# A change to a kernel

A Trainium2 kernel in Tile. Each change is traced through the code before it is run; then its result is given, and at the end why.

## The inputs

From the reference program:

~~~python
kernel_name = 'mk_conv_preact_d2_conv_nhwc32_4b165c'
def setup_inputs(seed: int = 0):
    np.random.seed(seed)
    _w = jnp.asarray
    def _rec_inputs():
        import jax
        import jax.numpy as jnp
        _gk = jax.random.key(seed)
        x = -0.0002928 + 1 * jax.random.normal(jax.random.fold_in(_gk, 1), (16, 256, 32, 32), jnp.float32)
        return x
    x = _rec_inputs()
    def _L0_conv_setup():
        import jax, jax.numpy as jnp
        import numpy as np
        B, C, W, H = (16, 256, 32, 32)
        HEADS = 4
        key = jax.random.key(seed)
        ks = jax.random.split(key, 9)
        d = C // HEADS
        return {'x': jax.random.normal(ks[0], (B, C, W, H), jnp.float32), 'Wq': jax.random.normal(ks[1], (C, C), jnp.float32) * 0.05, 'bq': jax.random.normal(ks[2], (C,), jnp.float32) * 0.05, 'Wk': jax.random.normal(ks[3], (C, C), jnp.float32) * 0.05, 'bk': jax.random.normal(ks[4], (C,), jnp.float32) * 0.05, 'Wv': jax.random.normal(ks[5], (C, C), jnp.float32) * 0.05, 'bv': jax.random.normal(ks[6], (C,), jnp.float32) * 0.05, 'rel_h': jax.random.normal(ks[7], (1, HEADS, d, 1, H), jnp.float32), 'rel_w': jax.random.normal(ks[8], (1, HEADS, d, W, 1), jnp.float32)}
    _L0_conv_all = _L0_conv_setup()
    _L0_conv_in = {k: v for k, v in _L0_conv_all.items() if k in ('Wq', 'bq', 'Wk', 'bk', 'Wv', 'bv', 'rel_h', 'rel_w', )}
    del _L0_conv_all
    def _L1_conv_setup():
        import jax, jax.numpy as jnp
        import numpy as np
        B, C, W, H = (16, 256, 32, 32)
        HEADS = 4
        key = jax.random.key(seed)
        ks = jax.random.split(key, 9)
        d = C // HEADS
        return {'x': jax.random.normal(ks[0], (B, C, W, H), jnp.float32), 'Wq': jax.random.normal(ks[1], (C, C), jnp.float32) * 0.05, 'bq': jax.random.normal(ks[2], (C,), jnp.float32) * 0.05, 'Wk': jax.random.normal(ks[3], (C, C), jnp.float32) * 0.05, 'bk': jax.random.normal(ks[4], (C,), jnp.float32) * 0.05, 'Wv': jax.random.normal(ks[5], (C, C), jnp.float32) * 0.05, 'bv': jax.random.normal(ks[6], (C,), jnp.float32) * 0.05, 'rel_h': jax.random.normal(ks[7], (1, HEADS, d, 1, H), jnp.float32), 'rel_w': jax.random.normal(ks[8], (1, HEADS, d, W, 1), jnp.float32)}
    _L1_conv_all = _L1_conv_setup()
    _L1_conv_in = {k: v for k, v in _L1_conv_all.items() if k in ('Wq', 'bq', 'Wk', 'bk', 'Wv', 'bv', 'rel_h', 'rel_w', )}
    del _L1_conv_all
    return {
        "x": x,
        "L0_conv_Wq": _L0_conv_in["Wq"],
        "L0_conv_bq": _L0_conv_in["bq"],
        "L0_conv_Wk": _L0_conv_in["Wk"],
        "L0_conv_bk": _L0_conv_in["bk"],
        "L0_conv_Wv": _L0_conv_in["Wv"],
        "L0_conv_bv": _L0_conv_in["bv"],
        "L0_conv_rel_h": _L0_conv_in["rel_h"],
        "L0_conv_rel_w": _L0_conv_in["rel_w"],
        "L1_conv_Wq": _L1_conv_in["Wq"],
        "L1_conv_bq": _L1_conv_in["bq"],
        "L1_conv_Wk": _L1_conv_in["Wk"],
        "L1_conv_bk": _L1_conv_in["bk"],
        "L1_conv_Wv": _L1_conv_in["Wv"],
        "L1_conv_bv": _L1_conv_in["bv"],
        "L1_conv_rel_h": _L1_conv_in["rel_h"],
        "L1_conv_rel_w": _L1_conv_in["rel_w"],
    }
~~~

## The kernel

This version passes the check below. Parts that the changes do not touch are left out, as marked.

~~~python
from contextlib import ExitStack
from itertools import chain
import concourse.bass as bass
import concourse.tile as tile
from concourse import mybir
from concourse.masks import make_identity
from concourse._compat import with_exitstack
F32 = mybir.dt.float32
F32R = mybir.dt.float32r
I32 = mybir.dt.int32
# ... lines 11 to 16 stand in the diff
EPS = 1e-5
SHIFT = 36.0
DEN_LO = 1e-22
DEN_HI = 1e24
class Shape:
    def __init__(self, x, layers):
        self.B, self.C, self.W, self.H = x.shape
        self.N = self.W * self.H
        self.NL = len(layers)
        self.HEADS = layers[0]["rel_h"].shape[1]
        self.D = self.C // self.HEADS
        self.CC = self.C // P
        self.NT = self.N // P
        self.NH = self.N // HALF
        self.GT = self.H // G
        self.COUNT = self.C * self.W * self.GT
        assert (self.D, self.CC, self.NT, self.NH, self.NL) == (64, 2, 8, 2, 2)
def flat(ap):
    return ap.rearrange("p w h -> p (w h)")
# ... lines 36 to 42 stand in the diff
    )
    NL = sh.NL
    Q = NT // 2
    XH = HALF // H
    xpool = ctx.enter_context(tc.tile_pool(name="xpool", bufs=5))
    gnpool = ctx.enter_context(tc.tile_pool(name="gnpool", bufs=2))
    small = ctx.enter_context(tc.tile_pool(name="small", bufs=2))
    kqpool = ctx.enter_context(tc.tile_pool(name="kqpool", bufs=2))
    vpool = ctx.enter_context(tc.tile_pool(name="vpool", bufs=2))
    ppool = ctx.enter_context(tc.tile_pool(name="ppool", bufs=12))
    apool = ctx.enter_context(tc.tile_pool(name="apool", bufs=3))
# ... lines 54 to 60 stand in the diff
        xt[b] = xpool.tile([P, CC, N], F32, tag="x", name=f"x_{b}")
        for cc in range(CC):
            nc.sync.dma_start(xt[b][:, cc, :], flat(x[b, cc * P : (cc + 1) * P]))
    def load_raw(name, parts):
        raw = ppool.tile([P, 2, HALF], F32, tag="p", name=name)
        for a, (l, part) in enumerate(parts):
            nc.sync.dma_start(
                raw[:, a, :].rearrange("p (oc c) -> p oc c", c=C),
# ... lines 69 to 76 stand in the diff
                    nc.tensor.transpose(
                        ps[:, a, cc * C + oc * P : cc * C + (oc + 1) * P],
                        raw[:, a, oc * C + cc * P : oc * C + (cc + 1) * P],
                        W.ident,
                    )
        for a, (l, part) in enumerate(parts):
            w = {"Wq": W.wq, "Wk": W.wk, "Wv": W.wv}[part][l]
            nc.scalar.copy(w.rearrange("p a c -> p (a c)"), ps[:, a, :])
    units = [(b, 0) for b in range(3)]
    for b in range(3, B):
        units += [(b - 3, 1), (b, 0)]
# ... lines 88 to 95 stand in the diff
    def grouped(t, g):
        return t.rearrange("p c (w g t) -> p g (c w) t", g=G, t=GT)[:, g]
    def of_group(u, g, func, into, **bias):
        junk = small.tile([P, CC * sh.W, GT], F32, tag="junk", name=f"junk_{u}_{g}")
        nc.scalar.activation(
            junk, grouped(xt[units[u][0]], g), func, accum_out=into[:, g : g + 1], **bias
        )
    def norm_sums(u, gs):
        if u not in reds:
# ... lines 105 to 112 stand in the diff
        for h in range(2):
            nc.tensor.matmul(
                pm[h * D : (h + 1) * D, :], W.avg[:, :D], red,
                start=False, stop=True, skip_group_check=True,
            )
    def norm_mean(u, pm):
        mean_of_rows(pm, reds.pop(u))
        negs[u] = small.tile([P, G], F32, tag="neg", name=f"neg_{u}")
        nc.scalar.mul(negs[u], pm, -1.0)
        sums[u] = small.tile([P, G], F32, tag="sum", name=f"sum_{u}")
    def norm_squares(u, gs):
        for g in gs:
            of_group(u, g, AF.Square, sums[u], bias=negs[u][:, g : g + 1])
    def norm_var(u, pm):
        mean_of_rows(pm, sums.pop(u))
        var = small.tile([P, G], F32, tag="var", name=f"var_{u}")
        nc.scalar.activation(var, pm, AF.Identity, bias=W.eps)
        rstd = small.tile([P, G], F32, tag="rstd", name=f"rstd_{u}")
        nc.gpsimd.tensor_tensor(rstd, var, W.mhalf[:, :G], ALU.pow)
        shift = small.tile([P, G], F32, tag="nshift", name=f"nshift_{u}")
        nc.gpsimd.tensor_tensor(shift, negs.pop(u), rstd, ALU.mult)
        rss[u] = (rstd, shift)
        xns[u] = gnpool.tile([P, CC, N], F32, tag="gn", name=f"xn_{u}")
    def norm_apply(u, gs):
        rstd, shift = rss[u]
        for g in gs:
            nc.scalar.activation(
                grouped(xns[u], g),
                grouped(xt[units[u][0]], g),
                AF.Identity,
# ... lines 143 to 208 stand in the diff
            ab[:, :, H + half * XH : H + (half + 1) * XH]
            .unsqueeze(3)
            .to_broadcast([P, 2, XH, H]),
            ALU.add,
        )
        seeds[blk, j] = ps
    def scores(blk, j):
        u, pr, half = blk
        ps = seeds.pop((blk, j))
        for h in range(2):
            hs = slice(h * D, (h + 1) * D)
            nc.tensor.matmul(
                ps[:, h, :],
                ks[u, pr][hs, j * P : (j + 1) * P],
                qs[u, pr][hs, half * HALF : (half + 1) * HALF],
                start=False,
                stop=True,
                skip_group_check=True,
            )
        p = ppool.tile([P, 2, HALF], F32, tag="p", name=f"p_{u}_{pr}_{half}_{j}")
        nc.scalar.activation(p, ps, AF.Exp, bias=W.shift)
        probs[blk, j] = p
    def add_up(blk, j):
        u, pr, half = blk
        if j == 0:
            return
        if j == 1:
            accs[blk] = apool.tile([P, 2, HALF], F32, tag="acc", name=f"acc_{u}_{pr}_{half}")
            nc.vector.tensor_tensor(accs[blk], probs[blk, 0], probs[blk, 1], ALU.add)
        else:
            nc.vector.tensor_tensor(accs[blk], accs[blk], probs[blk, j], ALU.add)
    def attend(blk, po, js):
        u, pr, half = blk
        for j in js:
            p = probs[blk, j]
            for h in range(2):
                c0 = pr * P + h * D
                nc.tensor.matmul(
                    po[h * D : (h + 1) * D, :],
                    vts[u][:, j, c0 : c0 + D],
                    p[:, h, :],
                    start=(j == 0),
                    stop=(j == NT - 1),
                )
    index, rdens, dens = {}, {}, {}
    def sums_of_p(two, pd):
        R = P // 4
        for x, blk in enumerate(two):
            acc = accs.pop(blk)
            for h in range(2):
                r0 = (2 * x + h) * R
                nc.tensor.matmul(
                    pd[r0 : r0 + R, :], W.ones[:, :R], acc[:, h, :],
                    start=True, stop=True, tile_position=(0, r0),
                )
# ... lines 264 to 385 stand in the diff
    load_x(0)
    raw0 = load_raw("raw0", [(0, "Wq"), (0, "Wk")])
    W.load_rest(nc.scalar, 0)
    raw1 = load_raw("raw1", [(0, "Wv"), (1, "Wv")])
    load_x(1)
    raw2 = load_raw("raw2", [(1, "Wq"), (1, "Wk")])
    load_x(2)
    W.load_rest(nc.sync, 1)
    def by_group(t, g0=0, g1=G):
        return t.rearrange("p c (w g t) -> p (c w) g t", g=G, t=GT)[:, :, g0:g1, :]
    def spread(t, g0=0, g1=G):
        return (
            t[:, g0:g1].unsqueeze(1).unsqueeze(3).to_broadcast([P, CC * sh.W, g1 - g0, GT])
        )
    def reduced(u):
        red = small.tile([P, CC, G], F32, tag="first_red", name=f"first_red_{u}")
        for cc in range(CC):
            nc.vector.tensor_reduce(
                red[:, cc, :],
                xt[units[u][0]][:, cc, :].rearrange("p (w g t) -> p g w t", g=G, t=GT),
                AX.XY,
                ALU.add,
            )
        return red
    def first_mean(u, pm, red):
        for cc in range(CC):
            nc.tensor.matmul(pm, W.avg, red[:, cc, :], start=(cc == 0), stop=(cc == CC - 1))
        negs[u] = small.tile([P, G], F32, tag="neg", name=f"neg_{u}")
        nc.scalar.mul(negs[u], pm, -1.0)
        sums[u] = small.tile([P, G], F32, tag="sum", name=f"sum_{u}")
        xns[u] = gnpool.tile([P, CC, N], F32, tag="gn", name=f"xn_{u}")
    def centred(u, g0, g1):
        nc.vector.tensor_tensor(
            by_group(xns[u], g0, g1),
            by_group(xt[units[u][0]], g0, g1),
            spread(negs[u], g0, g1),
            ALU.add,
        )
    def first_var(u, pm, red):
        nc.tensor.matmul(pm, W.avg, red, start=True, stop=True)
        var = small.tile([P, G], F32, tag="var", name=f"var_{u}")
        nc.vector.tensor_scalar(var, pm, EPS, None, ALU.add)
        rstd = small.tile([P, G], F32, tag="rstd", name=f"rstd_{u}")
        nc.gpsimd.tensor_tensor(rstd, var, W.mhalf[:, :G], ALU.pow)
        shift = small.tile([P, G], F32, tag="nshift", name=f"nshift_{u}")
# ... lines 431 to 439 stand in the diff
    sq = ppool.tile([P, 2, HALF], F32, tag="p", name="first_sq_0")
    sq = sq.rearrange("p a n -> p (a n)")[:, : CC * sh.W * (G - G1) * GT].rearrange(
        "p (w g t) -> p w g t", g=G - G1, t=GT
    )
    nc.vector.tensor_tensor(sq, by_group(xns[0], G1), by_group(xns[0], G1), ALU.mult)
    nc.vector.tensor_reduce(
# ... lines 446 to 452 stand in the diff
    norm_apply(0, range(G2))
# ... lines 454 to 461 stand in the diff
        sq = ppool.tile([P, 2, HALF], F32, tag="p", name=f"first_sq_1{cc}")
        sq = sq.rearrange("p a n -> p (a n)")
        nc.vector.tensor_tensor(sq, xns[1][:, cc, :], xns[1][:, cc, :], ALU.mult)
        nc.vector.tensor_reduce(
# ... lines 466 to 481 stand in the diff
    C, H, N, CC, NT, NH, D, GT, HEADS = (
        sh.C, sh.H, sh.N, sh.CC, sh.NT, sh.NH, sh.D, sh.GT, sh.HEADS
    )
    one = ctx.enter_context(tc.tile_pool(name="g_one", bufs=1))
    gn = ctx.enter_context(tc.tile_pool(name="g_gn", bufs=2))
    work = ctx.enter_context(tc.tile_pool(name="g_work", bufs=2))
    pp = ctx.enter_context(tc.tile_pool(name="g_p", bufs=5))
    ps2 = ctx.enter_context(tc.tile_pool(name="g_ps", bufs=2, space=bass.MemoryType.PSUM))
    ps1 = ctx.enter_context(tc.tile_pool(name="g_pt", bufs=2, space=bass.MemoryType.PSUM))
    pso = ctx.enter_context(tc.tile_pool(name="g_po", bufs=2, space=bass.MemoryType.PSUM))
    rel = []
    for l, lw in enumerate(layers):
        rel_l = one.tile([P, CC, N], F32, tag=f"rel{l}", name=f"g_rel{l}")
        for hd in range(HEADS):
            r0, pr = (hd % 2) * D, hd // 2
            rh = work.tile([P, H], F32, tag="rh", name=f"g_rh{l}{hd}")
            rw = work.tile([P, sh.W], F32, tag="rw", name=f"g_rw{l}{hd}")
            nc.sync.dma_start(rh[r0 : r0 + D], lw["rel_h"][0, hd].rearrange("d x y -> d (x y)"))
            nc.sync.dma_start(rw[r0 : r0 + D], lw["rel_w"][0, hd].rearrange("d x y -> d (x y)"))
            nc.vector.tensor_tensor(
                rel_l[r0 : r0 + D, pr, :].rearrange("p (w y) -> p w y", y=H),
                rh[r0 : r0 + D].unsqueeze(1).to_broadcast([D, sh.W, H]),
                rw[r0 : r0 + D].unsqueeze(2).to_broadcast([D, sh.W, H]),
                ALU.add,
            )
        rel.append(rel_l)
    def group_mean(src, name):
        red = work.tile([P, CC, G], F32, tag="red", name=f"g_red{name}")
        for cc in range(CC):
            nc.vector.tensor_reduce(
                red[:, cc, :],
                src[:, cc, :].rearrange("p (w g t) -> p g w t", g=G, t=GT),
                AX.XY,
                ALU.add,
            )
        pm = ps1.tile([P, HALF], F32, tag="t", name=f"g_pm{name}")
        for cc in range(CC):
            nc.tensor.matmul(
                pm[:, :G], W.avg, red[:, cc, :], start=(cc == 0), stop=(cc == CC - 1)
            )
        return pm[:, :G].unsqueeze(2).to_broadcast([P, G, GT])
    def per_column(t):
        return t.unsqueeze(1).to_broadcast([P, CC * sh.W, H])
    def layer(xb, l):
        pm = group_mean(xb, f"m{l}")
        mean = work.tile([P, H], F32, tag="mean", name=f"g_mean{l}")
        nc.vector.tensor_copy(mean.rearrange("p (g t) -> p g t", t=GT), pm)
        xc = gn.tile([P, CC, N], F32, tag="gn", name=f"g_xc{l}")
        nc.gpsimd.tensor_tensor(rows(xc, H), rows(xb, H), per_column(mean), ALU.subtract)
        sq = gn.tile([P, CC, N], F32, tag="gn", name=f"g_sq{l}")
        nc.gpsimd.tensor_tensor(sq, xc, xc, ALU.mult)
        pv = group_mean(sq, f"v{l}")
        var = work.tile([P, H], F32, tag="var", name=f"g_var{l}")
        nc.vector.tensor_scalar(
            var.rearrange("p (g t) -> p g t", t=GT), pv, EPS, None, ALU.add
        )
        rstd = work.tile([P, H], F32, tag="rstd", name=f"g_rstd{l}")
        nc.gpsimd.tensor_tensor(rstd, var, W.mhalf, ALU.pow)
        nc.gpsimd.tensor_tensor(rows(xc, H), rows(xc, H), per_column(rstd), ALU.mult)
        vt = one.tile([P, NT, C], F32, tag="v", name=f"g_v{l}")
        for t in range(NT):
            pt = ps1.tile([P, HALF], F32, tag="t", name=f"g_pv{l}{t}")
            for cc in range(CC):
                nc.tensor.matmul(
                    pt[:, :C],
                    xc[:, cc, t * P : (t + 1) * P],
                    W.wv[l][:, cc, :],
# ... lines 549 to 551 left out
            nc.scalar.copy(vt[:, t, :], pt[:, :C])
        kq = {}
        for pr in range(CC):
            for which, w, bias in (("k", W.wk, W.bk), ("q", W.wq, W.bq)):
                pk = ps2.tile([P, NH, HALF], F32, tag="s", name=f"g_p{which}{l}{pr}")
                for nh in range(NH):
                    for cc in range(CC):
                        nc.tensor.matmul(
                            pk[:, nh, :],
                            w[l][:, cc, pr * P : (pr + 1) * P],
                            xc[:, cc, nh * HALF : (nh + 1) * HALF],
# ... lines 563 to 565 left out
                t = one.tile([P, N], F32, tag=f"{which}{pr}", name=f"g_{which}{l}{pr}")
                nc.scalar.activation(
                    t.rearrange("p (a n) -> p a n", a=NH),
                    pk,
# ... lines 570 to 572 left out
                kq[which, pr] = t
        for hd in range(HEADS):
            for half in range(NH):
                block(xb, l, hd, half, kq, vt)
    def block(xb, l, hd, half, kq, vt):
        r0, pr = (hd % 2) * D, hd // 2
        rs = slice(r0, r0 + D)
        name = f"{l}_{hd}_{half}"
        ps_ = []
        for s in range(HALF // P):
            i0 = half * HALF + s * P
            ps = ps2.tile([P, NH, HALF], F32, tag="s", name=f"g_ps{name}_{s}")
            for nh in range(NH):
                jc = slice(nh * HALF, (nh + 1) * HALF)
                nc.tensor.matmul(
                    ps[:, nh, :], kq["q", pr][rs, i0 : i0 + P], kq["k", pr][rs, jc],
                    start=True, stop=False,
                )
                nc.tensor.matmul(
                    ps[:, nh, :], rel[l][rs, pr, i0 : i0 + P], kq["q", pr][rs, jc],
                    start=False, stop=True,
                )
            nmax = work.tile([P, 1], F32, tag="nmax", name=f"g_nmax{name}_{s}")
            nc.vector.tensor_reduce(nmax, ps, AX.XY, ALU.max, negate=True)
            p = pp.tile([P, N], F32, tag="p", name=f"g_p{name}_{s}")
            den = work.tile([P, 1], F32, tag="den", name=f"g_den{name}_{s}")
            nc.scalar.activation(
                p.rearrange("p (a n) -> p a n", a=NH), ps, AF.Exp, bias=nmax, accum_out=den
            )
            rden = work.tile([P, 1], F32, tag="rden", name=f"g_rden{name}_{s}")
            nc.vector.reciprocal(rden, den)
            nc.vector.tensor_scalar(p, p, rden, None, ALU.mult)
            ps_.append(p)
        po = pso.tile([P, HALF], F32, tag="o", name=f"g_po{name}")
        for j in range(NT):
            pt = ps1.tile([P, HALF], F32, tag="t", name=f"g_pt{name}_{j}")
            for s, p in enumerate(ps_):
                nc.tensor.transpose(
                    pt[:, s * P : (s + 1) * P], p[:, j * P : (j + 1) * P], W.ident
                )
            at = work.tile([P, HALF], F32, tag="at", name=f"g_at{name}_{j}")
            nc.vector.tensor_copy(at, pt)
            nc.tensor.matmul(
                po,
                vt[:, j, pr * P : (pr + 1) * P],
                at,
                start=(j == 0),
                stop=(j == NT - 1),
            )
        xs = xb[rs, pr, half * HALF : (half + 1) * HALF]
        nc.vector.scalar_tensor_tensor(
            xs, po[rs, :], W.bv[l][rs, pr : pr + 1], xs, ALU.add, ALU.add
        )
    with tc.For_i(0, sh.B, 1) as b:
        xb = one.tile([P, CC, N], F32, tag="x", name="g_x")
        for cc in range(CC):
            nc.sync.dma_start(
                xb[:, cc, :],
                x[bass.ds(b, 1), cc * P : (cc + 1) * P].rearrange("o p w h -> p (o w h)"),
            )
        for l in range(sh.NL):
            layer(xb, l)
        for cc in range(CC):
            nc.sync.dma_start(
                out[bass.ds(b, 1), cc * P : (cc + 1) * P].rearrange("o p w h -> p (o w h)"),
                xb[:, cc, :],
            )
class Weights:
    def __init__(self, tc, sh, layers, const):
        nc = tc.nc
        self.sh, self.layers = sh, layers
        def new(name, shape):
            return const.tile(shape, F32, tag=name, name=name)
        self.ident = new("ident", [P, P])
        make_identity(nc, self.ident)
        self.avg, self.ones = new("avg", [P, P]), new("ones", [P, P])
        self.mhalf, self.shift, self.eps = new("mhalf", [P, sh.H]), new("shift", [P, 1]), new("eps", [P, 1])
        for t, v in (
            (self.avg, 1.0 / sh.COUNT),
            (self.ones, 1.0),
            (self.mhalf, -0.5),
            (self.shift, -SHIFT),
            (self.eps, EPS),
        ):
            nc.vector.memset(t, v)
        both = range(len(layers))
        self.wq, self.wk, self.wv = (
            [new(f"{n}{l}", [P, sh.CC, sh.C]) for l in both] for n in ("Wq", "Wk", "Wv")
        )
# ... lines 662 to 675 stand in the diff
                )
            if hd == 0:
                for name in ("bq", "bk", "bv"):
                    queue.dma_start(
                        getattr(self, name)[l], lw[name].rearrange("(cc p) -> p cc", p=P)
                    )
@with_exitstack
def kernel_body(
    ctx: ExitStack,
    tc: tile.TileContext,
    x: bass.AP,
    layers: list,
    out: bass.AP,
):
    nc = tc.nc
    sh = Shape(x, layers)
# ... lines 692 to 700 stand in the diff
            tc.tile_pool(name="chk_ps", bufs=1, space=bass.MemoryType.PSUM)
        )
        flatden = den_all.rearrange("p n e -> p (n e)")
        low = pool.tile([P, nblk * 8], F32, tag="low", name="low")
        nc.vector.tensor_scalar(low, flatden, DEN_LO, None, ALU.is_ge)
        good = pool.tile([P, nblk * 8], F32, tag="good", name="good")
        nc.vector.scalar_tensor_tensor(good, flatden, DEN_HI, low, ALU.is_le, ALU.mult)
        cnt = pool.tile([P, 1], F32, tag="cnt", name="cnt")
        nc.vector.tensor_reduce(cnt, good, AX.X, ALU.min)
        pc = psum.tile([P, 1], F32, tag="pc", name="pc")
        nc.tensor.matmul(pc[0:1, :], cnt, W.ones[:, 0:1], start=True, stop=True)
        flag = const.tile([1, 1], I32, tag="flag", name="flag")
        nc.vector.tensor_copy(flag, pc[0:1, :])
    ok = nc.values_load(flag[0:1, 0:1], min_val=0, max_val=P)
    with tc.If(ok < P):
        general_path(tc, sh, x, layers, out, W)
_PARTS = ["Wq", "bq", "Wk", "bk", "Wv", "bv", "rel_h", "rel_w"]
def kernel(**inputs):
    import numpy as _np
    import concourse.bacc as _bacc
    import concourse.tile as _tile
    from concourse import mybir as _mybir
    from concourse.bass_utils import run_bass_kernel_spmd as _run
    nc = _bacc.Bacc("TRN2", target_bir_lowering=False, num_devices=1)
    arrays = {}
    def given(name):
        a = _np.ascontiguousarray(inputs[name])
        arrays[f"in_{name}_dram"] = a
        return nc.dram_tensor(
            f"in_{name}_dram", a.shape, _mybir.dt.from_np(a.dtype), kind="ExternalInput"
        ).ap()
    x = given("x")
    layers = [{p: given(f"L{i}_conv_{p}") for p in _PARTS} for i in range(2)]
    out = nc.dram_tensor("out_0_dram", x.shape, _mybir.dt.float32, kind="ExternalOutput").ap()
    with _tile.TileContext(nc) as tc:
        kernel_body(tc, x, layers, out)
    r = _run(nc, [arrays], core_ids=[0])
    return r.results[0]["out_0_dram"]
~~~

## The check

Each version is built for the chip and then run in the instruction-level simulator with its race detector on. The run must end, and the outputs must be finite and agree with the reference within bounds. A version can fail by a data race, a semaphore race, a deadlock, NaN or inf, wrong values, a read of memory that it has not written, or a refusal by the build. The simulator fills memory that was never written with NaN and refuses most reads of bytes that still belong to an earlier tile. Tile gives a tile its slot at its first write; tiles of one tag take their slots in the order in which the code first writes them, while other ready work may be reordered; a deadlock over slots is found when the kernel is built. The race detector takes semaphore waits and drains, with what follows from them, as order. Queue order serves between TensorE's matmuls and transposes, except in the row-tile case below; on another engine it does not order a compute instruction's write after an earlier compute instruction's read, whatever the distance. It also counts as data races, when nothing orders them, two engines on one PSUM bank and 32-partition quadrant, reads included; two matmuls from different row tiles of one tiling mode into one bank and quadrant; and two Pool instructions in which different Q7 cores both read or both write the same 16 partitions, the cores being counted from each operand's start partition. A wait on an engine's compute instruction covers its earlier compute instructions. Most reads of SBUF or PSUM bytes last written under another tensor's name are refused, padding included.

## Change 1, to the kernel above

~~~diff
--- before.py
+++ after.py
@@ -11,6 +11,7 @@
 AF = mybir.ActivationFunctionType
 ALU = mybir.AluOpType
 AX = mybir.AxisListType
+SYNC = mybir.DependencyInfo(mybir.DependencyClass.Sync, mybir.DependencyReason.DATA)
 P = 128
 HALF = 512
 G = 16
@@ -36,7 +37,7 @@
 def rows(t, h):
     return t.rearrange("p c (w h) -> p (c w) h", h=h)
 @with_exitstack
-def fast_path(ctx, tc, sh, x, layers, out, W, den_all):
+def fast_path(ctx, tc, sh, x, layers, out, W, den_all, token):
     nc = tc.nc
     B, C, H, N, CC, NT, NH, D, GT = (
         sh.B, sh.C, sh.H, sh.N, sh.CC, sh.NT, sh.NH, sh.D, sh.GT
@@ -54,7 +55,7 @@
     fpool = ctx.enter_context(tc.tile_pool(name="fpool", bufs=2))
     opool = ctx.enter_context(tc.tile_pool(name="opool", bufs=2))
     dpool = ctx.enter_context(tc.tile_pool(name="dpool", bufs=2, space=bass.MemoryType.DRAM))
-    ps_s = ctx.enter_context(tc.tile_pool(name="ps_s", bufs=3, space=bass.MemoryType.PSUM))
+    ps_s = ctx.enter_context(tc.tile_pool(name="ps_s", bufs=1, space=bass.MemoryType.PSUM))
     ps_o = ctx.enter_context(tc.tile_pool(name="ps_o", bufs=1, space=bass.MemoryType.PSUM))
     xt = {}
     def load_x(b):
@@ -69,8 +70,8 @@
                 layers[l][part].rearrange("(oc p) c -> p oc c", p=P),
             )
         return raw, parts
-    def transposed(raw, parts):
-        ps = psum2(raw.name + "_t")
+    def transposed(tag, raw, parts):
+        ps = psum2(tag, raw.name + "_t")
         for a in range(2):
             for cc in range(CC):
                 for oc in range(CC):
@@ -88,8 +89,8 @@
     units += [(b, 1) for b in range(B - 3, B)]
     NU = len(units)
     ks, qs, abt, vts, xns = {}, {}, {}, {}, {}
-    def psum2(name):
-        return ps_s.tile([P, 2, HALF], F32, tag="s", name=name)
+    def psum2(tag, name):
+        return ps_s.tile([P, 2, HALF], F32, tag=tag, name=name)
     def psum_out(name):
         return ps_o.tile([P, 2, HALF], F32, tag="o", name=name)
     reds, negs, sums, rss = {}, {}, {}, {}
@@ -105,8 +106,8 @@
             reds[u] = small.tile([P, G], F32, tag="red", name=f"red_{u}")
         for g in gs:
             of_group(u, g, AF.Identity, reds[u])
-    def zeroed(name):
-        pm = psum2(name)[:, 0, :G]
+    def zeroed(tag, name):
+        pm = psum2(tag, name)[:, 0, :G]
         nc.vector.memset(pm, 0.0)
         return pm
     def mean_of_rows(pm, red):
@@ -143,66 +144,94 @@
                 bias=shift[:, g : g + 1],
                 scale=rstd[:, g : g + 1],
             )
-    def project(u, pr, which, banks=psum2):
+    LO, HI = slice(0, D), slice(D, P)
+    BANKS = ((LO, 0), (HI, 1)), ((LO, 1), (HI, 0))
+    def stretches(products):
+        done = []
+        def of(t):
+            if t == 1 and done:
+                done.append(nc.gpsimd.memset(token, 0.0).ins)
+                tc.add_manual_dep(done[1], done[0].name, SYNC, reason="first stretch done")
+            for ins in products(t):
+                if t == 0:
+                    done[:] = [ins.ins]
+                elif len(done) == 2:
+                    tc.add_manual_dep(ins.ins, done.pop().name, SYNC, reason="second stretch")
+        return of
+    def project(u, pr, which, pk):
         l = units[u][1]
         w, bias = (W.wk, W.bk) if which == "k" else (W.wq, W.bq)
-        pk = banks(f"p{which}_{u}_{pr}")
-        for nh in range(NH):
+        def products(t):
             for cc in range(CC):
-                nc.tensor.matmul(
-                    pk[:, nh, :],
-                    w[l][:, cc, pr * P : (pr + 1) * P],
-                    xns[u][:, cc, nh * HALF : (nh + 1) * HALF],
-                    start=(cc == 0),
-                    stop=(cc == CC - 1),
-                )
+                for rs, nh in BANKS[t]:
+                    yield nc.tensor.matmul(
+                        pk[:, nh, :],
+                        w[l][rs, cc, pr * P : (pr + 1) * P],
+                        xns[u][rs, cc, nh * HALF : (nh + 1) * HALF],
+                        start=(t == 0 and cc == 0),
+                        stop=(t == 1 and cc == CC - 1),
+                        skip_group_check=True,
+                    )
         def out_of_psum():
             t = kqpool.tile([P, N], F32, tag=which, name=f"{which}_{u}_{pr}")
             nc.scalar.activation(
                 t.rearrange("p (a n) -> p a n", a=NH), pk, AF.Identity, bias=bias[l][:, pr : pr + 1]
             )
             (ks if which == "k" else qs)[u, pr] = t
-        return out_of_psum
-    def positions(u, pr):
-        l = units[u][1]
-        pa = psum2(f"pa_{u}_{pr}").rearrange("p a (e r) -> p (a e) r", r=P)
-        for j in range(NT):
-            nc.tensor.matmul(
-                pa[:, j, :],
-                qs[u, pr][:, j * P : (j + 1) * P],
-                W.rel[l][:, pr, :],
-                start=(j % Q == 0),
-                stop=(j % Q == Q - 1),
-                skip_group_check=True,
-            )
-        def out_of_psum():
-            abt[u, pr] = kqpool.tile([P, NT, P], F32, tag="abt", name=f"abt_{u}_{pr}")
-            nc.scalar.copy(abt[u, pr], pa)
-        return out_of_psum
-    def values(u, g, banks=psum2):
+        return stretches(products), out_of_psum
+    def values(u, g, pv):
         l = units[u][1]
         if g == 0:
             vts[u] = vpool.tile([P, NT, C], F32, tag="v", name=f"v_{u}")
-        pv = banks(f"pv_{u}_{g}").rearrange("p a (b c) -> p (a b) c", c=C)
-        for i in range(4):
-            t = 4 * g + i
-            for cc in range(CC):
-                nc.tensor.matmul(
-                    pv[:, i, :],
-                    xns[u][:, cc, t * P : (t + 1) * P],
-                    W.wv[l][:, cc, :],
-                    start=(cc == 0 and i % 2 == 0),
-                    stop=(cc == CC - 1 and i % 2 == 1),
-                    skip_group_check=True,
-                )
+        pv = pv.rearrange("p a (b c) -> p a b c", c=C)
+        def products(t):
+            for i in range(2):
+                for cc in range(CC):
+                    for rs, a in BANKS[t]:
+                        j = 4 * g + 2 * a + i
+                        yield nc.tensor.matmul(
+                            pv[:, a, i, :],
+                            xns[u][rs, cc, j * P : (j + 1) * P],
+                            W.wv[l][rs, cc, :],
+                            start=(t == 0 and cc == 0 and i == 0),
+                            stop=(t == 1 and cc == CC - 1 and i == 1),
+                            skip_group_check=True,
+                        )
         def out_of_psum():
-            nc.scalar.copy(vts[u][:, 4 * g : 4 * g + 4, :], pv)
-        return out_of_psum
+            nc.scalar.copy(
+                vts[u][:, 4 * g : 4 * g + 4, :].rearrange("p (a b) c -> p a b c", a=2), pv
+            )
+        return stretches(products), out_of_psum
+    def positions(u, pr, pa):
+        l = units[u][1]
+        pa = pa.rearrange("p h (e r) -> p h e r", r=D)
+        def products(t):
+            if t == 1:
+                return
+            for j in range(NT):
+                for rs, h in BANKS[0]:
+                    yield nc.tensor.matmul(
+                        pa[:, h, j, :],
+                        qs[u, pr][rs, j * P : (j + 1) * P],
+                        W.rel[l][rs, pr, :],
+                        start=(j == 0),
+                        stop=(j == NT - 1),
+                        skip_group_check=True,
+                    )
+        def out_of_psum():
+            abt[u, pr] = kqpool.tile([P, 2, NT, D], F32, tag="abt", name=f"abt_{u}_{pr}")
+            nc.scalar.copy(abt[u, pr], pa)
+        return stretches(products), out_of_psum
+    def at_once(products, out_of_psum):
+        products(0)
+        products(1)
+        out_of_psum()
     seeds, probs, accs, outs = {}, {}, {}, {}
-    def seed(blk, j):
+    def seed(blk, j, tag):
         u, pr, half = blk
-        ps = (psum_out if j in (Q - 1, Q) else psum2)(f"ps_{u}_{pr}_{half}_{j}")
-        ab = abt[u, pr][:, j, :].rearrange("p (h r) -> p h r", h=2)
+        name = f"ps_{u}_{pr}_{half}_{j}"
+        ps = psum2(tag, name) if tag else psum_out(name)
+        ab = abt[u, pr][:, :, j, :]
         nc.vector.tensor_tensor(
             ps.rearrange("p h (w y) -> p h w y", y=H),
             ab[:, :, :H].unsqueeze(2).to_broadcast([P, 2, XH, H]),
@@ -264,122 +293,153 @@
     def take_out(blk, po):
         u, pr, half = blk
         if half == 0:
-            outs[blk] = opool.tile([P, HALF], F32, tag="ou", name=f"ou_{u}_{pr}")
-            nc.scalar.copy(outs[blk], po[:, 0, :])
+            outs[u, pr] = opool.tile([P, 3, HALF], F32, tag="od", name=f"od_{u}_{pr}")
+            nc.scalar.copy(outs[u, pr][:, 0, :], po[:, 0, :])
             return
-        both = opool.tile([P, 2, HALF], F32, tag="od", name=f"od_{u}_{pr}")
-        nc.scalar.copy(both, po)
-        outs[blk] = both[:, 0, :]
+        od = outs[u, pr]
+        nc.scalar.copy(od[:, 1:3, :], po)
         R = P // 4
         n = index[blk]
         for x in range(2):
             for h in range(2):
                 r0 = (2 * x + h) * R
                 nc.sync.dma_start(
-                    den_all[h * D : (h + 1) * D, n - 1 + x, :], both[r0 : r0 + 1, 1, :]
+                    den_all[h * D : (h + 1) * D, n - 1 + x, :], od[r0 : r0 + 1, 2, :]
                 )
-    def reciprocals(two):
-        u, pr, _ = two[0]
-        n = index[two[0]]
+    def reciprocals(u, pr):
+        n = index[u, pr, 0]
         r8 = fpool.tile([P, 2, 8], F32, tag="r8", name=f"r8_{u}_{pr}")
         nc.vector.reciprocal(r8, den_all[:, n : n + 2, :])
-        for x, blk in enumerate(two):
-            rd = dpool.tile([2, HALF], F32, tag="rd", name=f"rd_{u}_{pr}_{x}")
-            nc.sync.dma_start(rd.rearrange("h (a b) -> (h a) b", b=8), r8[:, x, :])
-            rdens[blk] = opool.tile([P, HALF], F32, tag=f"rden{x}", name=f"rden_{u}_{pr}_{x}")
-            for h in range(2):
-                nc.sync.dma_start(
-                    rdens[blk][h * D : (h + 1) * D, :], rd[h : h + 1, :].to_broadcast([D, HALF])
-                )
-    def finish(blk):
-        u, pr, half = blk
+        rd = dpool.tile([2, 2, HALF], F32, tag="rd", name=f"rd_{u}_{pr}")
+        for x in range(2):
+            nc.sync.dma_start(rd[:, x, :].rearrange("h (a b) -> h a b", b=8), r8[:, x, :])
+        rdens[u, pr] = opool.tile([P, 2, HALF], F32, tag="rden", name=f"rden_{u}_{pr}")
+        for h in range(2):
+            nc.sync.dma_start(
+                rdens[u, pr][h * D : (h + 1) * D],
+                rd[h : h + 1].to_broadcast([D, 2, HALF]),
+            )
+    def finish(u, pr):
         b, l = units[u]
-        xs = xt[b][:, pr, half * HALF : (half + 1) * HALF]
-        o = outs.pop(blk)
-        nc.vector.tensor_tensor(o, o, rdens.pop(blk), ALU.mult)
+        xs = xt[b][:, pr, :]
+        o = outs.pop((u, pr))[:, 0:2, :].rearrange("p a n -> p (a n)")
+        rden = rdens.pop((u, pr)).rearrange("p a n -> p (a n)")
+        nc.vector.tensor_tensor(o, o, rden, ALU.mult)
         nc.vector.scalar_tensor_tensor(xs, o, W.bv[l][:, pr : pr + 1], xs, ALU.add, ALU.add)
-        if l == NL - 1 and half == NH - 1:
-            nc.sync.dma_start(flat(out[b, pr * P : (pr + 1) * P]), xt[b][:, pr, :])
+        if l == NL - 1:
+            nc.sync.dma_start(flat(out[b, pr * P : (pr + 1) * P]), xs)
     blocks = [(u, pr, half) for u in range(NU) for pr in range(CC) for half in range(NH)]
     for n, blk in enumerate(blocks):
         index[blk] = n
     BPU = CC * NH
-    FIRST, SECOND = list(range(Q)), list(range(Q, NT))
-    GROUPS = (range(G // 2), range(G // 2, G))
-    def nothing():
+    ring = ["a", "b", "c"]
+    def nothing(*_):
         return None
     def prepare(u, b):
+        x, y = ring[0], ring[2]
         if b == 0:
-            return values(u, 1), project(u, 1, "q")
+            return (
+                values(u, 1, psum2(x, f"pv_{u}_1")),
+                project(u, 1, "q", psum2(y, f"pq_{u}_1")),
+            )
         if b == 1:
-            return project(u, 1, "k"), positions(u, 1)
-        if u + 1 == NU:
-            return nothing, nothing
+            return (
+                project(u, 1, "k", psum2(x, f"pk_{u}_1")),
+                positions(u, 1, psum2(y, f"pa_{u}_1")),
+            )
+        u += 1
+        if u == NU:
+            return (nothing, nothing), (nothing, nothing)
         if b == 2:
-            return project(u + 1, 0, "q"), project(u + 1, 0, "k")
-        return values(u + 1, 0), positions(u + 1, 0)
+            return (
+                project(u, 0, "q", psum2(x, f"pq_{u}_0")),
+                project(u, 0, "k", psum2(y, f"pk_{u}_0")),
+            )
+        return (
+            values(u, 0, psum2(x, f"pv_{u}_0")),
+            positions(u, 0, psum2(y, f"pa_{u}_0")),
+        )
     def block(n):
         blk = blocks[n]
         u, b = divmod(n, BPU)
         half = blk[2]
-        before = blocks[n - 2 : n] if half == 0 and n > 0 else None
+        before = blocks[n - 2][:2] if half == 0 and n > 0 else None
         after = blocks[n + 1] if n + 1 < len(blocks) else None
         one, two = u + 1 < NU, u + 2 < NU
-        seed(blk, Q - 1)
+        seed(blk, 3, None)
         if half == 1:
-            add_up(blocks[n - 1], NT - 2)
-            add_up(blocks[n - 1], NT - 1)
-        for j in FIRST:
+            add_up(blocks[n - 1], 7)
+        for j in range(4):
             scores(blk, j)
         if b == 2 and u + 3 < NU and units[u + 3][0] not in xt:
             load_x(units[u + 3][0])
-        first, second = prepare(u, b)
-        if b == 0 and one:
-            norm_apply(u + 1, GROUPS[0])
-        if b == 1 and two:
-            norm_sums(u + 2, GROUPS[1])
-        if b >= 2 and two:
-            norm_squares(u + 2, GROUPS[b - 2])
-        first()
-        second()
+        (first, first_out), (second, second_out) = prepare(u, b)
+        first(0)
+        seed(blk, 4, ring[1])
+        scores(blk, 4)
         add_up(blk, 1)
         if before:
-            reciprocals(before)
-        seed(blk, Q + 1)
-        seed(blk, Q)
-        if before:
+            reciprocals(*before)
+        if b == 0 and one:
+            norm_apply(u + 1, range(0, 5))
+        if b == 2 and two:
+            norm_squares(u + 2, range(0, 5))
+        second(0)
+        if half == 1:
+            second_out()
+        first(1)
+        first_out()
+        seed(blk, 5, None)
+        scores(blk, 5)
+        if half == 0:
             add_up(blk, 2)
             add_up(blk, 3)
-        seed(blk, Q + 2)
-        seed(blk, Q + 3)
-        if before:
-            finish(before[0])
-            finish(before[1])
-        else:
+            second(1)
+            second_out()
+        seed(blk, 6, ring[1])
+        scores(blk, 6)
+        seed(blk, 7, ring[2] if half == 1 else ring[0])
+        scores(blk, 7)
+        if half == 1:
             add_up(blk, 2)
             add_up(blk, 3)
-        for j in SECOND:
-            scores(blk, j)
         add_up(blk, 4)
-        add_up(blk, 5)
+        if before:
+            finish(*before)
+        if b == 0 and one:
+            norm_apply(u + 1, range(5, 10))
+        if b == 0 and two:
+            norm_sums(u + 2, range(0, 8))
+        if b == 1 and two:
+            norm_sums(u + 2, range(8, G))
+        if b == 2 and two:
+            norm_squares(u + 2, range(5, 10))
+        if b == 3 and two:
+            norm_squares(u + 2, range(10, G))
         po = psum_out(f"po_{n}")
-        attend(blk, po[:, 0, :], FIRST)
-        if two and half == 1:
-            pm = zeroed(f"pm_{n}")
-            (norm_mean if b == 1 else norm_var)(u + 2, pm)
-        attend(blk, po[:, 0, :], SECOND)
-        if b == 0 and two:
-            norm_sums(u + 2, GROUPS[0])
+        attend(blk, po[:, 0, :], range(6))
+        if half == 1:
+            add_up(blk, 5)
+            add_up(blk, 6)
+            if two:
+                pm = zeroed(ring[0], f"pm_{n}")
+                (norm_mean if b == 1 else norm_var)(u + 2, pm)
+            add_up(blk, 7)
+        attend(blk, po[:, 0, :], range(6, NT))
         if b == 1 and one:
-            norm_apply(u + 1, GROUPS[1])
+            norm_apply(u + 1, range(10, G))
+        if half == 0:
+            ring.reverse()
         if after:
-            seed(after, 0)
-        if half == 1:
+            seed(after, 0, ring[0])
+        if half == 0:
+            add_up(blk, 5)
+        if after:
+            seed(after, 1, ring[1])
+        if half == 0:
             add_up(blk, 6)
-            add_up(blk, 7)
         if after:
-            seed(after, 1)
-            seed(after, 2)
+            seed(after, 2, ring[2])
         if half == 1:
             sums_of_p(blocks[n - 1 : n + 1], po[:, 1, :])
         take_out(blk, po)
@@ -431,9 +491,9 @@
         nc.gpsimd.tensor_tensor(shift, negs[u], rstd, ALU.mult)
         rss[u] = (rstd, shift)
     G1, G2 = G // 2 + 1, G // 4 + 1
-    transposed(*raw0)
-    transposed(*raw1)
-    pm0 = psum2("pm_0")
+    transposed("a", *raw0)
+    transposed("b", *raw1)
+    pm0 = psum2("c", "pm_0")
     first_mean(0, pm0[:, 0, :G], reduced(0))
     norm_squares(0, range(G1))
     centred(0, G1, G)
@@ -446,7 +506,7 @@
         sums[0][:, G1:], sq.rearrange("p w g t -> p g w t"), AX.XY, ALU.add
     )
     first_var(0, pm0[:, 1, :G], sums.pop(0))
-    transposed(*raw2)
+    transposed("a", *raw2)
     pm1 = psum_out("pm_1")
     first_mean(1, pm1[:, 0, :G], reduced(1))
     centred(0, G2, G1)
@@ -454,8 +514,15 @@
     nc.vector.tensor_tensor(
         by_group(xns[0], G2), by_group(xns[0], G2), spread(rss[0][0], G2), ALU.mult
     )
-    project(0, 0, "q")()
-    project(0, 0, "k")()
+    (q, q_out), (k, k_out) = (
+        project(0, 0, which, psum2(tag, f"p{which}_0_0")) for which, tag in (("q", "b"), ("k", "c"))
+    )
+    q(0)
+    k(0)
+    q(1)
+    q_out()
+    k(1)
+    k_out()
     centred(1, 0, G)
     red = small.tile([P, CC, G], F32, tag="first_red", name="first_sums_1")
     for cc in range(CC):
@@ -466,16 +533,16 @@
             red[:, cc, :], sq.rearrange("p (w g t) -> p g w t", g=G, t=GT), AX.XY, ALU.add
         )
     nc.vector.tensor_tensor(sums[1], red[:, 0, :], red[:, 1, :], ALU.add)
-    positions(0, 0)()
+    at_once(*positions(0, 0, psum2("a", "pa_0_0")))
     first_var(1, pm1[:, 1, :G], sums.pop(1))
-    for j in range(Q - 1):
-        seed(blocks[0], j)
-    values(0, 0, psum_out)()
+    for j, tag in zip((0, 1, 2), (1, 2, 0)):
+        seed(blocks[0], j, ring[tag])
+    ring.append(ring.pop(0))
+    at_once(*values(0, 0, psum_out("pv_0_0")))
     for n in range(len(blocks)):
         block(n)
-    reciprocals(blocks[-2:])
-    finish(blocks[-2])
-    finish(blocks[-1])
+    reciprocals(*blocks[-1][:2])
+    finish(*blocks[-1][:2])
 @with_exitstack
 def general_path(ctx, tc, sh, x, layers, out, W):
     nc = tc.nc
@@ -662,14 +729,12 @@
         self.bq, self.bk, self.bv = (
             [new(f"{n}{l}", [P, sh.CC]) for l in both] for n in ("bq", "bk", "bv")
         )
-        self.rel = [new(f"rel{l}", [P, sh.CC, P]) for l in both]
-        for t in self.rel:
-            nc.vector.memset(t, 0.0)
+        self.rel = [new(f"rel{l}", [P, sh.CC, sh.D]) for l in both]
     def load_rest(self, queue, l):
         lw, D, H = self.layers[l], self.sh.D, self.sh.H
         for hd in range(self.sh.HEADS):
             r0, pr = (hd % 2) * D, hd // 2
-            for c0, part in ((r0, "rel_h"), (r0 + H, "rel_w")):
+            for c0, part in ((0, "rel_h"), (H, "rel_w")):
                 queue.dma_start(
                     self.rel[l][r0 : r0 + D, pr, c0 : c0 + H],
                     lw[part][0, hd].rearrange("d x y -> d (x y)"),
@@ -692,9 +757,10 @@
     const = ctx.enter_context(tc.tile_pool(name="const", bufs=1))
     nblk = sh.NL * sh.B * sh.CC * sh.NH
     den_all = const.tile([P, nblk, 8], F32, tag="den_all", name="den_all")
+    token = const.tile([1, 1], F32, tag="token", name="token")
     with tc.manual_schedule():
         W = Weights(tc, sh, layers, const)
-        fast_path(tc, sh, x, layers, out, W, den_all)
+        fast_path(tc, sh, x, layers, out, W, den_all, token)
     with ExitStack() as s:
         pool = s.enter_context(tc.tile_pool(name="chk", bufs=1))
         psum = s.enter_context(
~~~

### Trace

1. Hunks in order.
- `SYNC` and a `[1, 1]` SBUF tile `token` are added.
- `ps_s` goes from one tag with 3 bufs to tags "a", "b", "c" with 1 buf each; `psum2`, `transposed`, `zeroed` take the tag.
- `stretches`, `BANKS`: `project` and `values` split K into row tiles `LO` (0:64) and `HI` (64:128); `positions` uses one row tile per head.
- `abt` becomes `[P, 2, NT, D]`; `seed` reads `abt[:, :, j, :]`.
- `take_out`, `reciprocals`, `finish` work per `(u, pr)`: `od` `[P, 3, HALF]`, `rd` `[2, 2, HALF]`, `rden` `[P, 2, HALF]`.
- `prepare` and `block` are reordered around `ring`.
- The prologue gets fixed tags.
- `W.rel` shrinks to `[P, CC, D]` and loses its memset.

2. Space. PSUM: three tags of 2 banks plus "o" of 2 banks make 8 of 8. `opool` before: ou 2×2, od 2×4, rden0 and rden1 2×2 each, 20 KiB. After: od 2×6 and rden 2×4, 20 KiB. `abt` stays 4 KiB, `rel` shrinks. Nothing grows but `token`.

3. Row tiles in `project`. The Trainium skill, "PSUM — Partial Sum Buffer", warns that different row tiles must not write one bank together and that software must order them. Stretch 0 sends LO to bank 0 and HI to bank 1; stretch 1 swaps. Is LO→bank 1 ordered after HI→bank 1? `done[:] = [ins.ins]` keeps the last matmul of stretch 0; the Pool memset waits on it; the first matmul of stretch 1 waits on the memset through `done.pop().name`. A wait covers the earlier TensorE instructions. The second matmul, HI→bank 0, stands behind the first in TensorE's queue, so it follows that wait too. The chain closes it. Flags: `start=(t == 0 and cc == 0)` hits each bank once; all four (half, cc) terms reach each bank.

4. `values`: bank a holds j = 4g+2a+i. Only i=0, cc=0, t=0 starts; i=1 finds cleared bits at columns 256:512 and overwrites, later terms add. `(a b)` of `vts` gives index 2a+i, matching. `positions`: head h goes to bank h from its own row tile, 8×64 = 512 columns, no swap. Its `of(1)` still emits a memset, and `done` keeps two entries, harmlessly. `load_rest` fills columns 0:32 and 32:64 for all four heads, so `rel` is fully written. `seed` reads `:H` and `H + half*XH` up to 64, inside D.

5. `token` memsets are Pool writes after Pool writes of one element, all from core 0; Tile tracks them as accesses of one tile. Pool's neighbours `rstd` and `shift` touch other tiles.

6. Slots. Prologue: `zip((0,1,2),(1,2,0))` gives seed 0→b, 1→c, 2→a; the rotation makes `ring` [b, c, a], so seed j sits in `ring[j]`. Block 0: `pv` in b, `pq` in a, seed 4 in c, each after its Exp. "o" carries seed 3, seed 5, `po`. Seed 6 in c. Seed 7 in `ring[0]`=b after `first_out()`. Reverse gives [a, c, b]; seeds 0, 1, 2 of block 1 follow `second_out`, scores 6, scores 7. Block 1: `pk` in a, `pa` in b with `second_out()` before seed 7 in b; `pm` in a after `first_out()`. Every previous holder's last reader is written earlier, so no slot cycle forms.

7. Written bits. `scores` uses `start=False` onto a VectorE seed, so the bits must be set over both banks. After `project`, `values` and `positions` all 512 columns of both banks are written following the last start. `mean_of_rows` never starts. On "o": `pm1` sets 16 columns only, but `pv_0_0` refills both banks before seed 3. `attend` starts per head on its own two quadrants and fills bank 0; `sums_of_p` fills bank 1 per quadrant. No seed is overwritten.

8. Does a projection read `xns` before it is complete? Unit u+1 is applied as 0:5 and 5:10 at b=0, 10:16 at b=1, and first read at b=2: complete. `norm_sums` covers 0:8 at b=0 and 8:16 at b=1 before `norm_mean`. `norm_squares` covers 0:5, 5:10 at b=2 and 10:16 at b=3, before `norm_var`. Is `x` final when summed? `units` runs (0,0),(1,0),(2,0),(0,1),(3,0),(1,1),(4,0): (0,1) is unit 3, summed from unit 1, b=0. `finish(0, 1)` stands in that block ahead of `norm_sums(u + 2, range(0, 8))`. At the tail (13,0),(11,1),(14,0),(12,1),(15,0),(13,1),(14,1),(15,1): (15,0) is unit 28, (15,1) unit 31, again a gap of 3, closed by the same order.

9. `add_up`. Half 0: 1, 2, 3, 4, 5, 6, and 7 at the head of the next block. Half 1: 1 to 7, all before `sums_of_p`. `ppool` has 12 slots: p7 of the half-0 block plus eight new ones make 9. `accs` holds two of three.

10. `reciprocals`. `den_all[h*64+a, n, b]` holds denominator a*8+b of head h. The store `rd[:, x, :].rearrange("h (a b) -> h a b", b=8)` is [2, 64, 8] against `r8[:, x, :]` [128, 8]: 1024 elements each, same order. The element counts agree, and `take_out` already pairs unequal shapes; the Trainium skill does not say how the builder treats them. `rd[h : h + 1].to_broadcast([D, 2, HALF])` repeats a source, which is allowed. `od[:, 0:2]` is half 0 then half 1, matching `rden` and `xs`. `od[:, 2]` is read only in half 1, after `sums_of_p`.

11. Row tiles between consecutive tenants of one slot. `positions` writes bank 0 from LO, as `scores` does. `project` ends with HI→bank 0; the next `scores` writes LO→bank 0, but waits for `seed`, which waits for the ScalarE evacuation, which waits for the matmuls. `first(0)` waits on the Exp of its slot. `attend` into "o" follows Exp of scores 5. In the prologue `q` and `k` use different tags. All are chained through another engine.

12. Mixed starts. Within `pk`, the LO matmul's start clears bank 0 only; the HI start clears bank 1 only. In `pv`, stretch 1 never starts. `kqpool` with 2 bufs: `ks[u, 1]` is written at b=1 and first read at b=2; `qs[u+1, 0]` at b=2 takes the slot of `qs[u, 0]`, last read at b=1. `abt[u+1, 0]` at b=3 replaces `abt[u, 0]`, finished at b=1. `vts[u+1]` takes the second slot. `vts[u][:, 4:8]` is written at b=0 before `attend`.

13. Weighing. No certain fault was found in space, slots, flags or indices. The riskiest new access is the swapped-bank write of stretch 1, closed by the two `add_manual_dep` lines through the `token` memset, provided the wait is carried to the second matmul by queue order. The [2, 64, 8] store is the remaining build risk. The version is expected to pass.

Verdict before the run: it passes the check (chance of passing: 66 in 100).

### Result

The version passed the check. It also gave the right result on a Trainium2 chip.

## Why change 1 passed

A near version failed with a data race:

~~~text
PsumBankConflict: PSUM bank conflict (core 0): PE WRITE(pq_0_0_254) and the earlier PE WRITE(pq_0_0_254) both use PSUM bank 3, partitions 0-31, and nothing orders them: the earlier instruction is PE instruction #33 and engine PE is only synchronized with PE instructions through #29. PSUM collision: two Tensor Engine matmuls from different row tiles (stationary operands at SBUF partitions 64 and 0, tiling mode 64x128) write the same PSUM bank quadrant (partitions 0-127 and 0-127) without ordering. The PE array runs different row tiles of one tiling mode concurrently; on trn2 this is NRT error 1004 (PSUM_COLLISION) at 4 or more fp32 columns per matmul and silently wrong sums at 1-2 columns.
[cut]
~~~

From that version to this one (the hunks that bear on the fault; 5 others are left out):

~~~diff
--- before.py
+++ after.py
@@ -12,4 +12,5 @@
 ALU = mybir.AluOpType
 AX = mybir.AxisListType
+SYNC = mybir.DependencyInfo(mybir.DependencyClass.Sync, mybir.DependencyReason.DATA)
 P = 128
 HALF = 512
@@ -146,4 +147,16 @@
     LO, HI = slice(0, D), slice(D, P)
     BANKS = ((LO, 0), (HI, 1)), ((LO, 1), (HI, 0))
+    def stretches(products):
+        done = []
+        def of(t):
+            if t == 1 and done:
+                done.append(nc.gpsimd.memset(token, 0.0).ins)
+                tc.add_manual_dep(done[1], done[0].name, SYNC, reason="first stretch done")
+            for ins in products(t):
+                if t == 0:
+                    done[:] = [ins.ins]
+                elif len(done) == 2:
+                    tc.add_manual_dep(ins.ins, done.pop().name, SYNC, reason="second stretch")
+        return of
     def project(u, pr, which, pk):
         l = units[u][1]
@@ -152,5 +165,5 @@
             for cc in range(CC):
                 for rs, nh in BANKS[t]:
-                    nc.tensor.matmul(
+                    yield nc.tensor.matmul(
                         pk[:, nh, :],
                         w[l][rs, cc, pr * P : (pr + 1) * P],
@@ -166,5 +179,5 @@
             )
             (ks if which == "k" else qs)[u, pr] = t
-        return products, out_of_psum
+        return stretches(products), out_of_psum
     def values(u, g, pv):
         l = units[u][1]
@@ -189,5 +202,5 @@
                 vts[u][:, 4 * g : 4 * g + 4, :].rearrange("p (a b) c -> p a b c", a=2), pv
             )
-        return products, out_of_psum
+        return stretches(products), out_of_psum
     def positions(u, pr, pa):
         l = units[u][1]
@@ -502,6 +515,13 @@
         by_group(xns[0], G2), by_group(xns[0], G2), spread(rss[0][0], G2), ALU.mult
     )
-    at_once(*project(0, 0, "q", psum2("b", "pq_0_0")))
-    at_once(*project(0, 0, "k", psum2("c", "pk_0_0")))
+    (q, q_out), (k, k_out) = (
+        project(0, 0, which, psum2(tag, f"p{which}_0_0")) for which, tag in (("q", "b"), ("k", "c"))
+    )
+    q(0)
+    k(0)
+    q(1)
+    q_out()
+    k(1)
+    k_out()
     centred(1, 0, G)
     red = small.tile([P, CC, G], F32, tag="first_red", name="first_sums_1")
~~~

The change splits K into row tiles `LO` and `HI` with `BANKS = ((LO, 0), (HI, 1)), ((LO, 1), (HI, 0))`. At `t == 1` each bank of `pk` and `pv` passes to the other row tile. The rule comes from the Trainium skill, "PSUM — Partial Sum Buffer": different row tiles cannot use one bank at once, and software must order them. The message says the same. In the kernel before the change `project` contracted over all 128 partitions, so queue order served.

The near version has no `stretches`. Its message names two writes of `pq_0_0_254` into bank 3, stationary operands at partitions 64 and 0, with PE synchronized only through #29 against the earlier #33. The pair is likely HI→`nh` 1 of stretch 0 and LO→`nh` 1 opening stretch 1.

Here `done[:] = [ins.ins]` keeps the last matmul of stretch 0. `nc.gpsimd.memset(token, 0.0)` waits on it through `"first stretch done"`, and the first matmul of stretch 1 waits on the memset through `"second stretch"`. That wait covers all of stretch 0. The next matmul, HI→bank 0, carries no manual edge and starts later in program order. A version with the interleaved `q(0)`, `k(0)`, `q(1)` but no edges is not run. The chip run gave the right result, apart from the simulator's pass.

The trace in hindsight. Step 3 decided it: it named the bank swap and closed it with the two `add_manual_dep` edges, and the near version failed at that swap.

The pass settles two doubts of step 13: the [2, 64, 8] store against [128, 8] builds, and the detector accepts the second matmul of stretch 1 behind the first one's wait.

Step 10 rested on a guess about the builder, supported only by `take_out`. Step 11's "`attend` into "o" follows Exp of scores 5" gives no line for the order; `attend` at j = 0 reads `probs[blk, 0]`, and the order comes from reuse of the single slot.

To carry over. When a change splits a matmul's K into row tiles that accumulate into one PSUM tile, list which row tile writes which bank in each stretch. At every point where a bank and quadrant changes row tile within one tiling mode, find a semaphore wait that covers the earlier writers or an explicit drain, since TensorE queue order does not serve there.
